# A change to a kernel

A Trainium2 kernel in raw Bass. Each change is traced through the code before it is run; then its result is given, and at the end why.

## The inputs

From the reference program:

~~~python
kernel_name = 'mk_prb_d1_jaxref_r4_14a4fa'
~~~

The reference program's inputs, by name, type and shape:

~~~text
L0_attn_x: float32 [1, 4096, 256]
L0_attn_in_proj_w: float32 [1024, 256]
L0_attn_conv_w: float32 [512, 1, 4]
L0_attn_conv_b: float32 [512]
L0_attn_x_proj_w: float32 [544, 512]
L0_attn_dt_proj_w: float32 [512, 512]
L0_attn_dt_proj_b: float32 [512]
L0_attn_A_log: float32 [512, 16]
L0_attn_D: float32 [512]
L0_attn_out_proj_w: float32 [256, 512]
L0_ffn_gate_w: float32 [256, 8]
L0_ffn_w1: float32 [8, 256, 1024]
L0_ffn_w2: float32 [8, 1024, 256]
~~~

## The kernel

This version passes the check below. Parts that the changes do not touch are left out, as marked.

~~~python
from contextlib import ExitStack
import numpy as np
import concourse.bass as bass
from concourse import mybir
ALU = mybir.AluOpType
ACT = mybir.ActivationFunctionType
F32 = mybir.dt.float32
F32R = mybir.dt.float32r
I32 = mybir.dt.int32
AX_X = mybir.AxisListType.X
P = 128
L = 4096
D = 256
KD = D // P
DI = 512
CT = DI // P
S = 16
TAPS = 4
T = 256
NCH = L // T
TT = T // P
NT = L // P
SQ = 4
NQ = S // SQ
STEPS = CT * NQ
E = 8
F = 1024
FT = F // P
HF = F // 2
SLOTS = 72
GROUPS = NCH // 2
GS = 2 * STEPS
GM = SLOTS // (GROUPS - 2)
H_AT = [0, 4, 7, 10, 12, 14, 16, 19, 22, 26, 28, 30]
X_AT = (2, 3)
OUT_AT = 5
Z_AT = (6, 7)
DELTA_AT = (8, 10)
BC_AT = 11
CONV_AT = 3
SILU_AT = 7
SOFTPLUS_AT = 11
DX_AT = 13
CHOOSE_AT = 5
SCATTER_AT = (8, 28)
FOLD_FROM = GS - 4
AHEAD = 2
EPS = 1e-5
SP_CUT = 30.0
PJ_X, PJ_OUT, PJ_Z, PJ_DT, PJ_BC, PJ_SPREAD = 8, 10, 11, 13, 15, 16
PJ_HEAD = 15
def pj_index(J, r):
    if isinstance(J, int) and J == 0 and r < PJ_OUT:
        return PJ_HEAD + r
    if isinstance(J, int) and J >= NCH - 1 and r == PJ_OUT:
        return PJ_HEAD - 1 + 24 * (NCH - 1) + PJ_X + J - (NCH - 1)
    return PJ_HEAD - 1 + 24 * J + r
def pj_ahead(J, r):
    if isinstance(J, int) and J == 0:
        return {PJ_X: 0, PJ_X + 1: 1, PJ_Z: 2, PJ_Z + 1: 3, PJ_DT: 4, PJ_DT + 1: 5, PJ_BC: 6}.get(r, r - PJ_SPREAD + 7)
    return pj_index(J - 1, r)
def spread_use(J, q, i):
    if q < 2:
        return pj_ahead(J, PJ_SPREAD + 4 * q + i)
    return pj_index(J, 4 * (q - 2) + i)
def wait(eng, sem, value):
    if isinstance(value, int) and value <= 0:
        return
    eng.wait_ge(sem, value)
def mamba_moe_kernel(nc, x, in_wT, conv_w, conv_b, xp_w, bc_wT, dt_wT, dt_b, A_log, D_skip, out_wT,
                     gate_w, w1, w2, out):
    with ExitStack() as ctx:
        def sb(name, shape, dt=F32):
            return ctx.enter_context(nc.sbuf_tensor(name, shape, dt))
        def sem(name):
            return ctx.enter_context(nc.semaphore(name))
        xnT_d = nc.dram_tensor("xnT_d", [NCH, P, KD * T], F32, kind="Internal").ap()
        rows_d = nc.dram_tensor("rows_d", [(SLOTS + 8) * P, D], F32, kind="Internal").ap()
        yrows_d = nc.dram_tensor("yrows_d", [SLOTS * P, D], F32, kind="Internal").ap()
        mix_d = nc.dram_tensor("mix_d", [L, D], F32, kind="Internal").ap()
        w2s = sb("w2s", [P, E * FT * D])
        w1s = sb("w1s", [P, 3, KD, HF])
        w_in = sb("w_in", [P, KD, 2 * DI])
        w_dt = sb("w_dt", [P, CT, DI])
        w_bc = sb("w_bc", [P, CT, P])
        w_out = sb("w_out", [P, CT, D])
        ident = sb("ident", [P, P])
        pick = sb("pick", [P, 2 * S], F32R)
        a_neg = sb("a_neg", [P, CT, S])
        cw = sb("cw", [P, CT, TAPS])
        cb = sb("cb", [P, CT])
        dtb = sb("dtb", [P, CT])
        dskip = sb("dskip", [P, CT])
        gw = sb("gw", [P, KD, E])
        bc = sb("bc", [P, 2, S, T])
        xnT = sb("xnT", [P, KD, T])
        xres = sb("xres", [P, TT, D])
        xraw = sb("xraw", [P, CT, TAPS - 1 + T])
        xin = sb("xin", [P, 2, CT, T])
        delta = sb("delta", [P, 2, CT, T])
        dx = sb("dx", [P, 2, CT, T])
        gz = sb("gz", [P, 2, CT, T])
        u = sb("u", [P, 2, SQ * T])
        prod = sb("prod", [P, 2, SQ * T])
        half = sb("half", [P, 4, SQ * T // 2])
        carry = sb("carry", [P, CT, S])
        bcr = sb("bcr", [P, T], F32R)
        xs = sb("xs", [P, 3, D])
        xsT = sb("xsT", [P, KD, P])
        hT = sb("hT", [P, FT, P])
        pos = sb("pos", [P, 2, NT], I32)
        wgt = sb("wgt", [P, 2, NT])
        slot_e = sb("slot_e", [P, SLOTS + AHEAD], I32)
        xc = dx
        xnT_all = w2s[:, 0:L * KD].rearrange("p (j k t) -> p j k t", k=KD, t=T)
        xn_all = w2s[:, L * KD:].rearrange("p (n d) -> p n d", d=D)
        xw_tmp = delta.rearrange("p a c t -> p (a c t)").rearrange("p (c j) -> p c j", c=CT)
        dtw_tmp = dx.rearrange("p a c t -> p (a c t)").rearrange("p (c j) -> p c j", c=CT)
        w1s_flat = w1s.rearrange("p r k f -> p (r k f)")
        hT_flat = hT.rearrange("p f n -> p (f n)")
        zeros = w1s_flat[:, 0:8 * D]
        stats = w1s_flat[:, 8 * D:8 * D + 6 * NT].rearrange("p (n k) -> p n k", k=6)
        mv = w1s_flat[:, 9 * D:9 * D + 2 * NT].rearrange("p (n k) -> p n k", k=2)
        rstd = w1s_flat[:, 10 * D:10 * D + NT]
        ends_sum = w1s_flat[:, 11 * D:11 * D + SLOTS]
        fin = w1s_flat.rearrange("p (b d) -> p b d", d=D)
        upper = half[:, 0, 0:P]
        ones = half[:, 0, P:2 * P]
        pickf = half[:, 1, 64:96]
        em8i = half[:, 1, 96:104].bitcast(I32)
        em8 = half[:, 1, 104:112]
        sloti = half[:, 1, 112:112 + SLOTS].bitcast(I32)
        slotf = half[:, 1, 192:192 + SLOTS]
        small = [half[:, 1, 272 + 32 * i:304 + 32 * i] for i in range(6)]
        e8 = [half[:, 1, 464 + 8 * i:472 + 8 * i] for i in range(6)]
        hs = ctx.enter_context(nc.psum_tensor("hs", [P, 2, SQ * T], F32))
        ysum = ctx.enter_context(nc.psum_tensor("ysum", [P, 512], F32))
        pj = ctx.enter_context(nc.psum_tensor("pj", [P, 512], F32))
        m0 = ctx.enter_context(nc.psum_tensor("m0", [P, 512], F32))
        m1 = ctx.enter_context(nc.psum_tensor("m1", [P, 512], F32))
        def bank(m, what):
            return (m0, m1)[(m + (what == 1)) % 2]
        def hs_bank(J):
            return hs[:, J // 2 % 2, 512 * (J % 2):512 * (J % 2) + 512]
        w_merge, w_first, w_load, w2_load, x_load = sem("w_merge"), sem("w_first"), sem("w_load"), sem("w2_load"), [sem(f"x_load{i}") for i in range(8)]
        zero_ready, zero_stored = sem("zero_ready"), sem("zero_stored")
# ... lines 147 to 157 left out
        y_skip, gated = sem("y_skip"), sem("gated")
        pj_full, pj_free = sem("pj_full"), sem("pj_free")
        xnT_in, xres_in, mix_out = sem("xnT_in"), sem("xres_in"), sem("mix_out")
        halo_ready, conv_t, conv_done, xin_ready = (
# ... lines 162 to 179 left out
        N_W = 10
        N_CONST = 6
        def shared_u(g, kk):
            return isinstance(g, int) and g == 0 and SCATTER_AT[0] <= kk < SCATTER_AT[1] and kk % 2 == 1
        block = ctx.enter_context(nc.Block())
        @block.sync
        def _(sp):
# ... lines 187 to 197 left out
            def load_xnT(J):
                nc.sync.dma_start(xnT[:].rearrange("p k t -> p (k t)"),
                                  xnT_d[bass.ds(J, 1), :, :].rearrange("o p n -> (o p) n")).then_inc(xnT_in, 16)
            def expert_of(slot):
                return sp.value_load(slot_e[0:1, bass.ds(slot, 1)], min_val=0, max_val=E - 1)
            def load_w1(e, hf, ring):
                nc.sync.dma_start(w1s[:, ring].rearrange("p k f -> p (k f)"),
                                  w1[bass.ds(2 * e + hf, 1), :, :].rearrange("o p n -> (o p) n")).then_inc(w1_in[ring], 16)
            def load_rows(slot, ring):
                nc.sync.dma_start(xs[:, ring, :], rows_t[bass.ds(slot, 1), :, :].rearrange("o p d -> (o p) d")
                                  ).then_inc(xs_in[ring], 16)
            def load_w2(e):
                nc.sync.dma_start(w2s[:, e * FT * D:(e + 1) * FT * D], w2[e]).then_inc(w2_load, 16)
            def load_mix(n):
                b = n % 4
                sp.wait_ge(mix_out, 16 * (n // TT + 1))
                if n == 0:
                    for r in range(3):
                        sp.wait_ge(w1_in[r], 16 * (2 * SLOTS // 3 + 1))
                    sp.wait_ge(h_full, 2 * SLOTS + 2)
                wait(sp, fin_out[b], 16 * (n // 4))
                nc.sync.dma_start(fin[:, 3 * b, :], mix_t[:, n, :]).then_inc(mix_in[b], 16)
            def store_out(n):
                sp.wait_ge(fin_ready, n + 1)
                src = fin[:, 3 * (n % 4), :] if n < NT - TT else xres[:, n % TT, :]
                nc.sync.dma_start(out_t[:, n, :], src).then_inc(fin_out[n % 4], 16)
# ... lines 224 to 227 left out
            def body(g, first=False, last=False):
                blocks = not (first or last)
                for kk in range(GS):
                    ci, k = kk // STEPS, kk % STEPS
                    J = 2 * g + ci
                    if k == 8 and not last:
                        sp.wait_ge(pj_full, pj_index(J, PJ_Z + 1) + 1)
                        load_xnT(J + 2)
                    if k == 7:
                        if not (first and ci == 0):
                            sp.wait_ge(pj_free, pj_index(J, PJ_OUT) + 1)
                            nc.sync.dma_start(mix_t[:, bass.ds(TT * (J - 1), TT), :], xres[:]).then_inc(mix_out, 16)
                    if k == 10:
# ... lines 241 to 265 left out
            def block_loads(g, kk, m):
                slot = GM * (g - 1) + m
                if kk == H_AT[m]:
                    e, e_next = expert_of(slot + 1), expert_of(slot + 2)
                    sp.wait_ge(h_full, 2 * slot + 3)
                    load_w1(e, 1, (2 * m + 3) % 3)
                    sp.wait_ge(h_full, 2 * slot + 4)
                    load_w1(e_next, 0, (2 * m + 4) % 3)
            def block_rows(g, kk, m):
                slot = GM * (g - 1) + m
                if kk == H_AT[m]:
                    sp.wait_ge(ys_out[(m + 2) % 3], 16 * (4 * (g - 1) + (m + 2) // 3 + 1))
                    load_rows(slot + 2, (m + 2) % 3)
            def store_block(g, kk, m):
                slot = GM * (g - 1) + m
                if kk == min(H_AT[m] + 2, GS - 1):
                    sp.wait_ge(y_ready, slot + 2)
                    nc.sync.dma_start(yrows_t[bass.ds(slot, 1), :, :].rearrange("o p d -> (o p) d"),
                                      xs[:, m % 3, :]).then_inc(ys_out[m % 3], 16)
# ... lines 285 to 297 left out
        def _(pool):
# ... lines 299 to 315 left out
            def scatter(n, c):
                nc.gpsimd.indirect_dma_start(
                    out=rows_d, out_offset=bass.IndirectOffsetOnAxis(ap=pos[:, c, n:n + 1], axis=0),
                    in_=xn_all[:, n, :], in_offset=None).then_inc(scattered, 16)
            def gather(n):
                b = n % 4
                wait(pool, fin_ready, n - 3)
                for c in range(2):
                    nc.gpsimd.indirect_dma_start(
                        out=fin[:, 3 * b + 1 + c, :], out_offset=None, in_=yrows_d,
                        in_offset=bass.IndirectOffsetOnAxis(ap=pos[:, c, n:n + 1], axis=0)).then_inc(pick_in[b], 16)
            def make_u(g, kk):
                states = SQ // 2 if shared_u(g, kk) else SQ
                ci, k = kk // STEPS, kk % STEPS
                J, c, q = 2 * g + ci, k // NQ, k % NQ
                K = GS * g + kk
                if k == 0:
                    pool.wait_ge(dx_ready, J + 1)
                if c == 0:
                    pool.wait_ge(pj_free, spread_use(J, q, 1) + 1)
                wait(pool, scan_done, K - 1)
                nc.gpsimd.tensor_tensor(
                    u[:, kk % 2, 0:states * T].rearrange("p (s t) -> p s t", s=states),
                    dx[:, ci, c, :].unsqueeze(1).broadcast_to([P, states, T]),
                    bc[:, 0, SQ * q:SQ * q + states, :], ALU.mult).then_inc(u_done, 1)
            def halve(g, kk):
                K = GS * g + kk
                pool.wait_ge(mul_done, K + 1)
                if not (isinstance(K, int) and K < GS):
                    pool.wait_ge(sum_done, K - 3)
                nc.gpsimd.tensor_tensor(half[:, kk % 4, :], prod[:, kk % 2, 0:SQ * T // 2],
                                        prod[:, kk % 2, SQ * T // 2:SQ * T], ALU.add).then_inc(half_done, 1)
            def quarter(g, kk):
                pool.wait_ge(half_done, GS * g + kk - FOLD_FROM + 1)
                nc.gpsimd.tensor_tensor(half[:, kk % 4, 0:T], half[:, kk % 4, 0:T], half[:, kk % 4, T:2 * T],
                                        ALU.add).then_inc(quarter_done, 1)
            def gate(g, ci, c):
                J = 2 * g + ci
                if c == 0:
                    pool.wait_ge(z_ready, J + 1)
                pool.wait_ge(y_skip, CT * J + c + 1)
                nc.gpsimd.tensor_tensor(gz[:, ci % 2, c, :], xin[:, ci % 2, c, :], gz[:, ci % 2, c, :],
                                        ALU.mult).then_inc(gated, 1)
            def body(g, first=False, last=False):
                for kk in range(GS):
                    before = (g, kk - 1) if kk > 0 else (g - 1, GS - 1)
                    folded = not ((last and kk > 0) or (first and kk - 1 < FOLD_FROM))
                    if folded:
                        halve(*before)
                    if not (first or last) and kk % 4 == 3:
                        gate(g, (kk - 7) // STEPS, (kk // 4 - 1) % CT)
                    if not (last and kk == GS - 1):
                        make_u(g if kk < GS - 1 else g + 1, (kk + 1) % GS)
                    if folded:
                        quarter(*before)
                    if (first or last) and kk % 4 == 1 and not (first and kk == 1):
                        gate(g, (kk - 5) // STEPS, (kk // 4 - 1) % CT)
                    if first and SCATTER_AT[0] <= kk < SCATTER_AT[1]:
# ... lines 374 to 393 left out
        def _(act):
            def load(dst, src, s=w_load):
                nc.scalar.dma_start(dst, src).then_inc(s, 16)
# ... lines 397 to 409 left out
            def copy_T(J):
                act.wait_ge(head_T, J + 1)
                nc.scalar.activation(xnT_all[:, J].rearrange("p k t -> p (k t)"), hs_bank(J), ACT.Copy
                                     ).then_inc(head_Tcopy, 1)
            def copy_wm(jt):
                act.wait_ge(wm_full, jt + 1)
                nc.scalar.activation(w_dt[:, jt, :], (m0, m1)[jt % 2][:], ACT.Copy).then_inc(wm_free, 1)
            def copy_x(J, pair):
                act.wait_ge(pj_full, pj_ahead(J, PJ_X + pair) + 1)
                if pair == 0:
                    act.wait_ge(halo_ready, J + 1)
                nc.scalar.activation(xraw[:, 2 * pair:2 * pair + 2, TAPS - 1:],
                                     pj[:].rearrange("p (c t) -> p c t", c=2), ACT.Copy).then_inc(pj_free, 1)
            def copy_z(J, ci, pair):
                act.wait_ge(pj_full, pj_ahead(J, PJ_Z + pair) + 1)
                nc.scalar.activation(gz[:, ci, 2 * pair:2 * pair + 2, :],
                                     pj[:].rearrange("p (c t) -> p c t", c=2), ACT.Copy).then_inc(pj_free, 1)
            def silus(J, ci):
                act.wait_ge(pj_free, pj_ahead(J, PJ_Z + 1) + 1)
                nc.scalar.activation(gz[:, ci], gz[:, ci], ACT.Silu).then_inc(z_ready, 1)
                for c in range(CT):
                    act.wait_ge(conv_done, CT * J + c + 1)
                    nc.scalar.activation(xin[:, ci, c, :], xc[:, ci, c, :], ACT.Silu,
                                         bias=cb[:, c:c + 1]).then_inc(xin_ready, 1)
                nc.scalar.preload_act_table_set("natural_log_exp_and_others")
            def softplus(J, par):
                act.wait_ge(sp_min, J + 1)
                nc.scalar.activation(xc[:, par], xc[:, par], ACT.Exp).then_inc(sp_exp, 1)
                act.wait_ge(sp_exp, J + 1)
                nc.scalar.activation(xc[:, par], xc[:, par], ACT.Ln, bias=1.0).then_inc(sp_ln, 1)
            def spread_copy(J, q, i, first=False):
                act.wait_ge(pj_full, spread_use(J, q, i) + 1)
                if i == 0 and not first:
                    act.wait_ge(u_done, STEPS * (J - 1) + STEPS - NQ + q + 1)
                    act.wait_ge(mul_done, STEPS * (J - 1) + STEPS - NQ + q + 1)
                s0 = SQ * q + 2 * (i % 2)
                nc.scalar.activation(bc[:, i // 2, s0:s0 + 2, :].rearrange("p s t -> p (s t)"),
                                     pj[:], ACT.Copy).then_inc(pj_free, 1)
            def gelu(slot, m, hf):
                if hf == 0:
                    act.wait_ge(y_full, slot + 1)
                act.wait_ge(h_full, 2 * slot + hf + 3)
                nc.scalar.activation(hT[:, 4 * hf:4 * hf + 4, :].rearrange("p f n -> p (f n)"),
                                     bank(m, hf)[:], ACT.Gelu_apprx_tanh).then_inc(h_act, 1)
            def decay(g, kk):
                ci, k = kk // STEPS, kk % STEPS
                J, c, q = 2 * g + ci, k // NQ, k % NQ
                if k == 0:
                    act.wait_ge(delta_ready, J + 1)
                wait(act, mul_done, GS * g + kk - 1)
                for s in range(SQ):
                    ins = nc.scalar.activation(hs[:, kk % 2, s * T:(s + 1) * T], delta[:, ci, c, :], ACT.Exp,
                                               scale=a_neg[:, c, SQ * q + s:SQ * q + s + 1])
                ins.then_inc(exp_done, 1)
            copy_wm(0)
            copy_wm(1)
            act.wait_ge(var_ready, 1)
            nc.scalar.activation(small[1], small[0], ACT.Sqrt).then_inc(root_ready, 1)
            copy_wm(2)
            copy_wm(3)
            copy_T(0)
            copy_x(0, 0)
            copy_T(1)
            copy_x(0, 1)
            copy_T(2)
            copy_z(0, 0, 0)
            copy_T(3)
            copy_z(0, 0, 1)
            act.wait_ge(w_load, 16 * N_W)
            silus(0, 0)
            for J in range(4, 8):
                copy_T(J)
            nc.scalar.activation(a_neg[:], a_neg[:], ACT.Exp).then_inc(a_exp, 1)
            for J in range(8, 12):
                copy_T(J)
            softplus(0, 0)
            for i in range(8):
                if i < 4:
                    copy_T(12 + i)
                spread_copy(0, i // 4, i % 4, True)
                if i == 3:
                    act.wait_ge(a_ready, 1)
                    decay(0, 0)
            def body(g, first=False, last=False):
                for kk in range(GS):
                    ci, k = kk // STEPS, kk % STEPS
                    J = 2 * g + ci
                    if not (last and kk == GS - 1):
                        decay(g if kk < GS - 1 else g + 1, (kk + 1) % GS)
                    if first and kk == CHOOSE_AT + 1:
                        act.wait_ge(gap_ready, 1)
                        nc.scalar.activation(small[3], small[3], ACT.Exp).then_inc(gap_exp, 1)
                    prep = not (last and ci == 1)
                    if prep:
                        if k in X_AT:
                            copy_x(J + 1, X_AT.index(k))
                        if k in Z_AT:
                            copy_z(J + 1, 1 - ci, Z_AT.index(k))
                        if k == SILU_AT:
                            silus(J + 1, 1 - ci)
                        if k == SOFTPLUS_AT:
                            softplus(J + 1, 1 - ci)
                    m = H_AT.index(kk) if not (first or last) and kk in H_AT else None
                    for i in range(4):
                        if i == 1 and m is not None:
                            nc.scalar.preload_act_table_set("gelu_apprx_tanh_and_others")
                        if k < 2:
                            spread_copy(J, 2 + k, i, first and ci == 0)
                        if prep and k >= 14:
                            spread_copy(J + 1, k - 14, i)
                        if i == 1 and m is not None:
                            gelu(GM * (g - 1) + m, m, 0)
                    if m is not None:
                        gelu(GM * (g - 1) + m, m, 1)
                        nc.scalar.preload_act_table_set("natural_log_exp_and_others")
            act.sem_inc(h_act, 2)
            body(0, first=True)
            with act.Fori(1, GROUPS - 1) as g:
                body(g)
            body(GROUPS - 1, last=True)
        @block.vector
        def _(dve):
            nc.vector.memset(xraw[:, :, 0:TAPS - 1], 0.0).then_inc(halo_ready, 1)
            dve.wait_ge(const_ready, N_CONST)
            nc.vector.tensor_copy(pick[:], pickf).then_inc(pick_ready, 1)
            nc.vector.tensor_copy(em8, em8i)
            nc.vector.tensor_copy(slotf, sloti)
            for n in range(NT + 2):
                if n < NT:
                    if n % 4 == 0:
                        dve.wait_ge(x_load[n // 4], 16)
                    nc.vector.bn_stats(stats[:, n, :], xn_all[:, n, :]).then_inc(stats_done, 1)
                if n >= 2:
                    dve.wait_ge(stats_done, n - 1)
                    nc.vector.bn_aggr(mv[:, n - 2, :], stats[:, n - 2, :]).then_inc(mean_done, 1)
            count = [0]
            def then(ins):
                count[0] += 1
                ins.then_inc(rt, 1)
                dve.wait_ge(rt, count[0])
            dve.wait_ge(mean_done, NT)
            nc.vector.tensor_scalar(small[0], mv[:, :, 1], EPS, None, ALU.add).then_inc(var_ready, 1)
            dve.wait_ge(root_ready, 1)
            then(nc.vector.reciprocal(small[2], small[1]))
            then(nc.vector.tensor_tensor(small[3], small[2], small[2], ALU.mult))
            then(nc.vector.tensor_tensor(small[3], small[3], small[0], ALU.mult))
            then(nc.vector.tensor_scalar(small[3], small[3], -0.5, 1.5, ALU.mult, ALU.add))
            then(nc.vector.tensor_tensor(rstd, small[2], small[3], ALU.mult))
            with dve.Fori(0, NT // 4) as i:
                for j in range(4):
                    row = xn_all[:, bass.ds(4 * i + j, 1), :].rearrange("p o d -> p (o d)")
                    nc.vector.tensor_scalar(row, row, mv[:, bass.ds(4 * i + j, 1), 0:1].rearrange("p o k -> p (o k)"),
                                            rstd[:, bass.ds(4 * i + j, 1)], ALU.subtract, ALU.mult
                                            ).then_inc(xn_ready, 1)
            def v(i):
                return w1s_flat[:, D * i:D * i + NT * E].rearrange("p (n e) -> p n e", e=E)
            lg = m1[:, 0:NT * E].rearrange("p (n e) -> p n e", e=E)
            shape = [P, NT, E]
            em8_b = em8.unsqueeze(1).broadcast_to(shape)
            def over_e(a):
                return a.unsqueeze(2).broadcast_to(shape)
            best, pick1, second, pick2 = small[0], v(2), small[1], v(4)
            def choose():
                dve.wait_ge(zero_stored, 16 * (SLOTS // 8 + 1))
                dve.wait_ge(gate_done, NT)
                then(nc.vector.tensor_reduce(best, lg, AX_X, ALU.max))
                then(nc.vector.tensor_tensor(v(0), lg, over_e(best), ALU.is_equal))
                then(nc.vector.tensor_tensor(v(1), v(0), em8_b, ALU.mult))
                then(nc.vector.tensor_reduce(small[2], v(1), AX_X, ALU.min))
                then(nc.vector.tensor_tensor(pick1, em8_b, over_e(small[2]), ALU.is_equal))
                then(nc.vector.scalar_tensor_tensor(out=v(3), in0=pick1, scalar=-3.0e38, in1=lg, op0=ALU.mult, op1=ALU.add))
                then(nc.vector.tensor_reduce(second, v(3), AX_X, ALU.max))
                then(nc.vector.tensor_tensor(v(0), v(3), over_e(second), ALU.is_equal))
                then(nc.vector.tensor_tensor(v(1), v(0), em8_b, ALU.mult))
                then(nc.vector.tensor_reduce(small[2], v(1), AX_X, ALU.min))
                then(nc.vector.tensor_tensor(pick2, em8_b, over_e(small[2]), ALU.is_equal))
                nc.vector.tensor_tensor(v(5), pick1, pick2, ALU.add).then_inc(mask_ready, 1)
                nc.vector.tensor_tensor(small[3], second, best, ALU.subtract).then_inc(gap_ready, 1)
            def place():
                dve.wait_ge(gap_exp, 1)
                then(nc.vector.tensor_scalar(small[4], small[3], 1.0, None, ALU.add))
                then(nc.vector.reciprocal(wgt[:, 0, :], small[4]))
                nc.vector.tensor_tensor(wgt[:, 1, :], small[3], wgt[:, 0, :], ALU.mult)
                dve.wait_ge(prefix_ready, 1)
                below = m0[:, 0:256].rearrange("p (n e) -> p n e", e=E)
                total = m0[:, 256:512].rearrange("p (n e) -> p n e", e=E)
                for e in range(E):
                    ins = nc.vector.tensor_tensor_scan(v(6)[:, :, e], ones[:, 0:NT], total[:, :, e], 0.0, ALU.mult, ALU.add)
                then(ins)
                then(nc.vector.tensor_tensor(v(7), v(6), total, ALU.subtract))
                then(nc.vector.tensor_tensor(v(7), v(7), below, ALU.add))
                then(nc.vector.tensor_scalar(e8[0].bitcast(I32), v(6)[:, NT - 1, :], float(P - 1), None, ALU.add))
                then(nc.vector.tensor_scalar(e8[1].bitcast(I32), e8[0].bitcast(I32), 7, None, ALU.arith_shift_right))
                then(nc.vector.tensor_copy(e8[2], e8[1].bitcast(I32)))
                then(nc.vector.tensor_tensor_scan(e8[3], ones[:, 0:E], e8[2], 0.0, ALU.mult, ALU.add))
                then(nc.vector.tensor_tensor(e8[4], e8[3], e8[2], ALU.subtract))
                then(nc.vector.tensor_scalar(e8[5], e8[4], float(P), None, ALU.mult))
                then(nc.vector.tensor_tensor(v(7), v(7), e8[5].unsqueeze(1).broadcast_to(shape), ALU.add))
                for c, one in ((0, pick1), (1, pick2)):
                    then(nc.vector.tensor_tensor(v(0), one, v(7), ALU.mult))
                    then(nc.vector.tensor_reduce(small[2], v(0), AX_X, ALU.add))
                    then(nc.vector.tensor_copy(pos[:, c, :], small[2]))
                ends = hT_flat[:, 0:SLOTS * E].rearrange("p (n e) -> p n e", e=E)
                then(nc.vector.tensor_tensor(ends, slotf.unsqueeze(2).broadcast_to([P, SLOTS, E]),
                                             e8[3].unsqueeze(1).broadcast_to([P, SLOTS, E]), ALU.is_ge))
                then(nc.vector.tensor_reduce(ends_sum, ends, AX_X, ALU.add))
                nc.vector.memset(slot_e[:, SLOTS:], 0)
                nc.vector.tensor_scalar(slot_e[:, 0:SLOTS], ends_sum, float(E - 1), None, ALU.min
                                        ).then_inc(route_ready, 1)
            def conv(J, par, c, first=False):
                if c % 2 == 0:
                    dve.wait_ge(pj_free, pj_ahead(J, PJ_X + c // 2) + 1)
                if first:
                    dve.wait_ge(wm_full, CT)
                    dve.wait_ge(w_load, 16 * N_W)
                nc.vector.tensor_scalar(xc[:, par, c, :], xraw[:, c, 0:T], cw[:, c, 0:1], None, ALU.mult
                                        ).then_inc(conv_t, 1)
                for tap in range(1, TAPS):
                    dve.wait_ge(conv_t, 3 * CT * J + 3 * c + tap)
                    ins = nc.vector.scalar_tensor_tensor(out=xc[:, par, c, :], in0=xraw[:, c, tap:tap + T],
                                                         scalar=cw[:, c, tap:tap + 1], in1=xc[:, par, c, :],
                                                         op0=ALU.mult, op1=ALU.add)
                    ins.then_inc(conv_done if tap == TAPS - 1 else conv_t, 1)
                if c == CT - 1:
                    nc.vector.tensor_copy(xraw[:, :, 0:TAPS - 1], xraw[:, :, T:T + TAPS - 1]).then_inc(halo_ready, 1)
            def copy_delta(J, ci, pair):
                dve.wait_ge(pj_full, pj_ahead(J, PJ_DT + pair) + 1)
                for j in range(2):
                    c = 2 * pair + j
                    ins = nc.vector.tensor_scalar(delta[:, ci, c, :], pj[:, T * j:T * j + T], dtb[:, c:c + 1], None,
                                                  ALU.add)
                ins.then_inc(pj_free, 1)
            def cut(J, ci):
                dve.wait_ge(pj_free, pj_ahead(J, PJ_DT + 1) + 1)
                nc.vector.tensor_scalar(xc[:, ci], delta[:, ci], SP_CUT, None, ALU.min).then_inc(sp_min, 1)
            def split_bc(J):
                dve.wait_ge(pj_full, pj_ahead(J, PJ_BC) + 1)
                nc.vector.tensor_copy(bcr[:], pj[:, 0:T]).then_inc(bcr_round, 1)
                dve.wait_ge(bcr_round, J + 1)
                ins = nc.vector.tensor_tensor(bcr[2 * S:4 * S, :], pj[2 * S:4 * S, 0:T],
                                              bcr[2 * S:4 * S, :].bitcast(F32), ALU.subtract)
                ins.then_inc(pj_free, 1)
            def finish_delta(J, ci):
                dve.wait_ge(sp_ln, J + 1)
                nc.vector.tensor_tensor(delta[:, ci], delta[:, ci], xc[:, ci], ALU.max).then_inc(delta_ready, 1)
                dve.wait_ge(delta_ready, J + 1)
                nc.vector.tensor_tensor(dx[:, ci], delta[:, ci], xin[:, ci], ALU.mult).then_inc(dx_ready, 1)
                if isinstance(J, int):
                    dve.wait_ge(dx_ready, J + 1)
            def skip_term(g, ci, c):
                J = 2 * g + ci
                dve.wait_ge(sum_done, STEPS * J + NQ * c + NQ)
                nc.vector.scalar_tensor_tensor(out=xin[:, ci % 2, c, :], in0=xin[:, ci % 2, c, :], scalar=dskip[:, c:c + 1],
                                               in1=ysum[:, 0:T], op0=ALU.mult, op1=ALU.add).then_inc(y_skip, 1)
            def add_experts(n):
                b = n % 4
                if n < NT - TT:
                    acc = fin[:, 3 * b, :]
                    dve.wait_ge(mix_in[b], 16 * (n // 4 + 1))
                else:
                    acc = xres[:, n % TT, :]
                    dve.wait_ge(pj_free, pj_index(NCH, PJ_OUT) + 1)
                dve.wait_ge(pick_in[b], 32 * (n // 4 + 1))
                nc.vector.scalar_tensor_tensor(out=acc, in0=fin[:, 3 * b + 1, :], scalar=wgt[:, 0, n:n + 1], in1=acc,
                                               op0=ALU.mult, op1=ALU.add).then_inc(fin_half, 1)
                dve.wait_ge(fin_half, n + 1)
                nc.vector.scalar_tensor_tensor(out=acc, in0=fin[:, 3 * b + 2, :], scalar=wgt[:, 1, n:n + 1], in1=acc,
                                               op0=ALU.mult, op1=ALU.add).then_inc(fin_ready, 1)
            def copy_xsT(slot, m):
                dve.wait_ge(xsT_full, slot + 1)
                dve.wait_ge(h_full, 2 * slot + 2)
                nc.vector.tensor_copy(xsT[:].rearrange("p k n -> p (k n)"), bank(m, 'T')[:, 0:KD * P]).then_inc(xsT_ready, 1)
            def copy_y(slot, m):
                dve.wait_ge(y_full, slot + 2)
                nc.vector.tensor_copy(xs[:, m % 3, :], bank(m, 'y')[:, 0:D]).then_inc(y_ready, 1)
            def add_x(J):
                dve.wait_ge(pj_full, pj_index(J + 1, PJ_OUT) + 1)
                dve.wait_ge(xres_in, 16 * (J + 1))
                ins = nc.vector.tensor_tensor(xres[:].rearrange("p n d -> p (n d)"), pj[:],
                                              xres[:].rearrange("p n d -> p (n d)"), ALU.add)
                ins.then_inc(pj_free, 1)
            for c in range(CT):
                conv(0, 0, c, c == 0)
            dve.wait_ge(a_exp, 1)
            nc.vector.tensor_scalar(a_neg[:], a_neg[:], -1.0, None, ALU.mult).then_inc(a_ready, 1)
            copy_delta(0, 0, 0)
            copy_delta(0, 0, 1)
            cut(0, 0)
            split_bc(0)
            finish_delta(0, 0)
            def body(g, first=False, last=False):
                blocks = not (first or last)
                for kk in range(GS):
                    ci, k = kk // STEPS, kk % STEPS
                    J, c, q = 2 * g + ci, k // NQ, k % NQ
                    K = GS * g + kk
                    prep = not (last and ci == 1)
                    at_zero = first and ci == 0
                    if shared_u(g, kk):
                        if c == 0:
                            dve.wait_ge(pj_free, spread_use(J, q, 1) + 1)
                        nc.vector.tensor_tensor(
                            u[:, kk % 2, SQ * T // 2:].rearrange("p (s t) -> p s t", s=SQ // 2),
                            dx[:, ci, c, :].unsqueeze(1).broadcast_to([P, SQ // 2, T]),
                            bc[:, 0, SQ * q + SQ // 2:SQ * q + SQ, :], ALU.mult).then_inc(own_u, 1)
                        dve.wait_ge(own_u, len([i for i in range(kk + 1) if shared_u(g, i)]))
                    dve.wait_ge(exp_done, K + 1)
                    dve.wait_ge(u_done, K + 1)
                    if not at_zero:
                        dve.wait_ge(carry_saved, K - STEPS + 1)
                    for s in range(SQ):
                        h = hs[:, kk % 2, s * T:(s + 1) * T]
                        start = 0.0 if at_zero else carry[:, c, SQ * q + s:SQ * q + s + 1]
                        ins = nc.vector.tensor_tensor_scan(h, h, u[:, kk % 2, s * T:(s + 1) * T], start, ALU.mult, ALU.add)
                    ins.then_inc(scan_done, 1)
                    for m in range(GM - 1):
                        if blocks and kk == H_AT[m] + 2:
                            copy_y(GM * (g - 1) + m, m)
                    if (first or last) and kk % 4 == 1 and not (first and kk == 1):
                        skip_term(g, (kk - 5) // STEPS, (kk // 4 - 1) % CT)
                    if blocks and kk % 4 == 3:
                        skip_term(g, (kk - 7) // STEPS, (kk // 4 - 1) % CT)
                    dve.wait_ge(scan_done, K + 1)
                    nc.vector.tensor_copy(carry[:, c, SQ * q:SQ * q + SQ],
                                          hs[:, kk % 2, :].rearrange("p (s t) -> p s t", s=SQ)[:, :, T - 1]
                                          ).then_inc(carry_saved, 1)
                    if c == 0:
                        dve.wait_ge(pj_free, spread_use(J, q, 3) + 1)
                    if blocks or (first and kk - 2 >= FOLD_FROM) or (last and kk < 2):
                        dve.wait_ge(half_done, K - 1 - FOLD_FROM)
                    else:
                        wait(dve, sum_done, K - 1)
                    nc.vector.tensor_tensor(prod[:, kk % 2, :], hs[:, kk % 2, :],
                                            bc[:, 1, SQ * q:SQ * q + SQ, :].rearrange("p s t -> p (s t)"),
                                            ALU.mult).then_inc(mul_done, 1)
                    if first and kk == CHOOSE_AT:
                        choose()
                    if first and kk == CHOOSE_AT + 1:
                        place()
                    if blocks and kk + 1 in H_AT:
                        copy_xsT(GM * (g - 1) + H_AT.index(kk + 1), H_AT.index(kk + 1))
                    if kk == GS - 1 and not last:
                        copy_xsT(GM * g, 0)
                    if k == OUT_AT and not at_zero:
                        add_x(J - 1)
                    if prep:
                        if CONV_AT <= k < CONV_AT + CT:
                            conv(J + 1, 1 - ci, k - CONV_AT)
                        if k in DELTA_AT:
                            copy_delta(J + 1, 1 - ci, DELTA_AT.index(k))
                        if k == DELTA_AT[1]:
                            cut(J + 1, 1 - ci)
                        if k == BC_AT:
                            split_bc(J + 1)
                        if k == DX_AT:
                            finish_delta(J + 1, 1 - ci)
                    if last and kk >= 3:
                        add_experts(kk - 3)
                    if blocks and kk == GS - 1:
                        copy_y(GM * (g - 1) + GM - 1, GM - 1)
            dve.sem_inc(y_ready, 1)
            body(0, first=True)
            with dve.Fori(1, GROUPS - 1) as g:
                body(g)
            body(GROUPS - 1, last=True)
            skip_term(GROUPS - 1, 1, CT - 1)
            add_x(NCH - 1)
            for n in range(GS - 3, NT):
                add_experts(n)
        @block.tensor
        def _(pe):
            def head_transpose(J):
                wait(pe, head_Tcopy, J - 3)
                for tt in range(TT):
                    pe.wait_ge(xn_ready, TT * J + tt + 1)
                    for kd in range(KD):
                        ins = nc.tensor.transpose(hs_bank(J)[:, kd * T + tt * P:kd * T + tt * P + P],
                                                  xn_all[:, TT * J + tt, kd * P:kd * P + P], ident[:])
                ins.then_inc(head_T, 1)
            def merge(jt):
                wait(pe, wm_free, jt - 1)
                for it in range(CT):
                    ins = nc.tensor.matmul((m0, m1)[jt % 2][:], xw_tmp[:, it, P * jt:P * jt + P], dtw_tmp[:, it, :],
                                           start=(it == 0), stop=(it == CT - 1))
                ins.then_inc(wm_full, 1)
            def logits(n):
                pe.wait_ge(head_Tcopy, n // TT + 1)
                if n == 0:
                    pe.wait_ge(wm_free, CT)
                for kd in range(KD):
                    ins = nc.tensor.matmul(m1[:, E * n:E * n + E], xnT_all[:, n // TT, kd, P * (n % TT):P * (n % TT) + P],
                                           gw[:, kd, :], start=(kd == 0), stop=(kd == KD - 1))
                ins.then_inc(gate_done, 1)
            def prefixes():
                pe.wait_ge(mask_ready, 1)
                mask = w1s_flat[:, 5 * D:5 * D + NT * E]
                nc.tensor.matmul(m0[:, 0:256], upper, mask, start=True, stop=True)
                nc.tensor.matmul(m0[:, 256:512], ones, mask, start=True, stop=True).then_inc(prefix_ready, 1)
            def in_proj(J, r, m):
                wait(pe, pj_free, pj_ahead(J, r))
                rows = xnT
                if isinstance(J, int) and J == 0:
                    rows = xnT_all[:, 0]
                elif m == 0:
                    pe.wait_ge(xnT_in, 16 * J)
                for j in range(2):
                    for kd in range(KD):
                        ins = nc.tensor.matmul(pj[:, T * j:T * j + T], w_in[:, kd, P * (m + j):P * (m + j + 1)],
                                               rows[:, kd, :], start=(kd == 0), stop=(kd == KD - 1))
                ins.then_inc(pj_full, 1)
            def delta_proj(J, ci, pair):
                wait(pe, pj_free, pj_ahead(J, PJ_DT + pair))
                if pair == 0:
                    pe.wait_ge(xin_ready, CT * (J + 1))
                for j in range(2):
                    e0 = P * (2 * pair + j)
                    for c in range(CT):
                        ins = nc.tensor.matmul(pj[:, T * j:T * j + T], w_dt[:, c, e0:e0 + P], xin[:, ci, c, :],
                                               start=(c == 0), stop=(c == CT - 1))
                ins.then_inc(pj_full, 1)
            def bc_proj(J, ci):
                wait(pe, pj_free, pj_ahead(J, PJ_BC))
                for c in range(CT):
                    ins = nc.tensor.matmul(pj[:, 0:T], w_bc[:, c, :], xin[:, ci, c, :],
                                           start=(c == 0), stop=(c == CT - 1))
                ins.then_inc(pj_full, 1)
            def spread(J, q, i):
                wait(pe, pj_free, spread_use(J, q, i))
                for j in range(2):
                    row = S * (i // 2) + SQ * q + 2 * (i % 2) + j
                    ins = nc.tensor.matmul(pj[:, T * j:T * j + T], pick[:, row:row + 1].broadcast_to([P, P]), bcr[:],
                                           start=True, stop=True)
                ins.then_inc(pj_full, 1)
            def out_proj(J, ci):
                wait(pe, pj_free, pj_index(J + 1, PJ_OUT))
                pe.wait_ge(gated, CT * (J + 1))
                for tt in range(TT):
                    for c in range(CT):
                        ins = nc.tensor.matmul(pj[:, D * tt:D * tt + D], gz[:, ci, c, P * tt:P * tt + P], w_out[:, c, :],
                                               start=(c == 0), stop=(c == CT - 1))
                ins.then_inc(pj_full, 1)
            def sum_states(g, kk, folded):
                K = GS * g + kk
# ... lines 853 to 865 left out
            def block_T(g, m):
                slot = GM * (g - 1) + m
                pe.wait_ge(xs_in[m % 3], 16 * (4 * (g - 1) + m // 3 + 1))
                pe.wait_ge(h_act, 2 * slot + 2)
                for kd in range(KD):
                    ins = nc.tensor.transpose(bank(m, 'T')[:, P * kd:P * kd + P], xs[:, m % 3, P * kd:P * kd + P], ident[:])
                ins.then_inc(xsT_full, 1)
# ... lines 873 to 888 left out
            def block_y(g, m, i, e):
                slot = GM * (g - 1) + m
                if i % 2 == 0:
                    pe.wait_ge(h_act, 2 * slot + 3 + i // 2)
                for f in (2 * i, 2 * i + 1):
                    ins = nc.tensor.matmul(bank(m, 'y')[:, 0:D], hT[:, f, :], w2s[:, bass.ds(e * (FT * D) + f * D, D)],
                                           start=(f == 0), stop=(f == FT - 1))
                if i == 3:
                    ins.then_inc(y_full, 1)
            def block_quarter(g, kk, i, e):
                for m in range(GM):
                    if kk == H_AT[m]:
                        block_h(g, m, i)
                    if kk == H_AT[m] + 1:
                        block_y(g, m, i, e)
# ... lines 904 to 929 left out
            pe.wait_ge(pick_ready, 1)
            pe.wait_ge(pj_free, pj_ahead(0, PJ_BC) + 1)
            for i in range(8):
                spread(0, i // 4, i % 4)
# ... lines 934 to 936 left out
            def body(g, first=False, last=False):
                blocks = not (first or last)
                for kk in range(GS):
                    ci, k = kk // STEPS, kk % STEPS
                    J = 2 * g + ci
                    prep = not (last and ci == 1)
                    e = None
                    if blocks:
# ... lines 945 to 949 left out
                    if blocks and kk + 1 in H_AT:
                        block_T(g, H_AT.index(kk + 1))
                    if kk == GS - 1 and not last:
                        block_T(g + 1, 0)
                    if prep and k in X_AT:
                        in_proj(J + 1, PJ_X + X_AT.index(k), 2 * X_AT.index(k))
                    if k == OUT_AT and not (first and ci == 0):
                        out_proj(J - 1, 1 - ci)
                    if prep and k in Z_AT:
                        in_proj(J + 1, PJ_Z + Z_AT.index(k), 4 + 2 * Z_AT.index(k))
                    if prep and k in DELTA_AT:
                        delta_proj(J + 1, 1 - ci, DELTA_AT.index(k))
                    if prep and k == BC_AT:
                        bc_proj(J + 1, 1 - ci)
                    for i in range(4):
                        if first and kk < 6:
                            logits(8 + 4 * kk + i)
                        if k < 2:
                            spread(J, 2 + k, i)
                        if prep and k >= 14:
                            spread(J + 1, k - 14, i)
                        if blocks:
# ... lines 972 to 999 left out
_INS = {
# ... lines 1001 to 1004 left out
def kernel(L0_attn_x, L0_attn_in_proj_w, L0_attn_conv_w, L0_attn_conv_b, L0_attn_x_proj_w, L0_attn_dt_proj_w,
# ... lines 1006 to 1019 left out
    aps = [nc.dram_tensor(k, shape, F32, kind="ExternalInput").ap() for k, shape in _INS.items()]
    out = nc.dram_tensor("out", (L, D), F32, kind="ExternalOutput").ap()
# ... lines 1022 to 1025 left out
~~~

## The check

Each version is built for the chip and then run in the instruction-level simulator with its race detector on. The run must end, and the outputs must be finite and agree with the reference within bounds. A version can fail by a data race, a semaphore race, a deadlock, NaN or inf, wrong values, a read of memory that it has not written, or a refusal by the build. The simulator fills memory that was never written with NaN and refuses most reads of bytes that still belong to an earlier tile. The race detector takes semaphore waits and drains, with what follows from them, as order. Queue order serves between TensorE's matmuls and transposes, except in the row-tile case below; on another engine it does not order a compute instruction's write after an earlier compute instruction's read, whatever the distance. It also counts as data races, when nothing orders them, two engines on one PSUM bank and 32-partition quadrant, reads included; two matmuls from different row tiles of one tiling mode into one bank and quadrant; and two Pool instructions in which different Q7 cores both read or both write the same 16 partitions, the cores being counted from each operand's start partition. A wait on an engine's compute instruction covers its earlier compute instructions. Most reads of SBUF or PSUM bytes last written under another tensor's name are refused, padding included.

## Change 1, to the kernel above

~~~diff
--- before.py
+++ after.py
@@ -43,6 +43,7 @@
 DX_AT = 13
 CHOOSE_AT = 5
 SCATTER_AT = (8, 28)
+ACT_COPIES = (0,1)
 FOLD_FROM = GS - 4
 AHEAD = 2
 EPS = 1e-5
@@ -513,9 +514,9 @@
                     for i in range(4):
                         if i == 1 and m is not None:
                             nc.scalar.preload_act_table_set("gelu_apprx_tanh_and_others")
-                        if k < 2:
+                        if k < 2 and i in ACT_COPIES:
                             spread_copy(J, 2 + k, i, first and ci == 0)
-                        if prep and k >= 14:
+                        if prep and k >= 14 and i in ACT_COPIES:
                             spread_copy(J + 1, k - 14, i)
                         if i == 1 and m is not None:
                             gelu(GM * (g - 1) + m, m, 0)
@@ -656,6 +657,11 @@
                 nc.vector.tensor_tensor(dx[:, ci], delta[:, ci], xin[:, ci], ALU.mult).then_inc(dx_ready, 1)
                 if isinstance(J, int):
                     dve.wait_ge(dx_ready, J + 1)
+            def spread_copy(J, q, i):
+                dve.wait_ge(pj_full, spread_use(J, q, i) + 1)
+                s0 = SQ * q + 2 * (i % 2)
+                nc.vector.tensor_copy(bc[:, i // 2, s0:s0 + 2, :].rearrange("p s t -> p (s t)"), pj[:]
+                                      ).then_inc(pj_free, 1)
             def skip_term(g, ci, c):
                 J = 2 * g + ci
                 dve.wait_ge(sum_done, STEPS * J + NQ * c + NQ)
@@ -722,6 +728,11 @@
                         start = 0.0 if at_zero else carry[:, c, SQ * q + s:SQ * q + s + 1]
                         ins = nc.vector.tensor_tensor_scan(h, h, u[:, kk % 2, s * T:(s + 1) * T], start, ALU.mult, ALU.add)
                     ins.then_inc(scan_done, 1)
+                    for i in range(4):
+                        if k < 2 and i not in ACT_COPIES:
+                            spread_copy(J, 2 + k, i)
+                        if prep and k >= 14 and i not in ACT_COPIES:
+                            spread_copy(J + 1, k - 14, i)
                     for m in range(GM - 1):
                         if blocks and kk == H_AT[m] + 2:
                             copy_y(GM * (g - 1) + m, m)
~~~

### Trace

1. The diff, hunk by hunk.
   - Constants: `ACT_COPIES = (0,1)` is new.
   - Scalar engine body: `spread_copy` now runs only for i in (0, 1), both for `k < 2` and for `k >= 14`.
   - Vector engine: a new `spread_copy(J, q, i)` waits on `pj_full`, copies `pj` into `bc[:, i // 2, s0:s0 + 2, :]` and increments `pj_free`. It has no `u_done` or `mul_done` wait.
   - Vector engine body: the copies for i = 2, 3 sit after the four scans of step kk and before `copy_y`, `skip_term`, the carry copy and the multiply.

2. Operands. `pj` is PSUM [P, 512] F32. The destination is `bc[:, 1, s0:s0+2, :]`, which is 2*256 = 512 F32 in SBUF. The Vector engine may read PSUM, only one input is in PSUM, and the copy is 512 to 512. The operands are legal and no space is added.

3. Does the `pj` handshake still count correctly? At J=1, k=0 there are four uses, r = 0..3. The Tensor engine's `spread` waits `pj_free` for the use number, writes and increments `pj_full`. The copier of that use waits `pj_full` at number+1 and increments `pj_free`. Scalar takes uses 0 and 1, Vector takes 2 and 3. Each increment is ordered behind the previous one through the Tensor engine, so two incrementing engines bring no ambiguity. No two engines hold the `pj` bank at once.

4. Is the write of `bc[:, 1, ...]` ordered after its old readers? The new copy has dropped `act.wait_ge(mul_done, STEPS * (J - 1) + STEPS - NQ + q + 1)`, and Vector queue order does not cover a write after a read. Take J+1 = 1, q = 0, at kk = 14. The last reader is the multiply of K = 12. Scalar's copy i = 0 waits `mul_done` >= 13 and then increments `pj_free`. Spread 1 waits for that, Scalar copies 1, spread 2 follows, and `pj_full` releases Vector. The chain carries the order. For J = 0, q = 2, 3 nothing has read these bytes yet.

5. Is the new data seen by its reader? The multiply at c = 0 keeps `dve.wait_ge(pj_free, spread_use(J, q, 3) + 1)`, now met by Vector's own copy. For q = 2 the copy is at k = 0 and the multiply at k = 2. The later c pass the same wait by program order. Pool and the shared `u` read only `bc[:, 0]`, still written by Scalar and guarded at use 1. Both are closed.

6. Can Scalar reach its copies 0 and 1 while Vector stands in step K before its multiply? `decay` for K+1 waits `mul_done` >= K, so multiplies 0..K-1 suffice. At k = 14 the copy wait is `mul_done` >= K-1. Scalar does not need Vector's current multiply.

7. Can the Tensor engine reach spreads 2 and 3 while Vector stands at the new copies? Its quarter loop issues, for each i, `spread(...)`, then under `if blocks:` work whose call is left out. `block_quarter` shows `block_h(g, m, i)` when `kk == H_AT[m]`, and it takes i, so it belongs to this loop.

   The steps with spreads are kk = 0, 1, 14..17, 30 and 31. `H_AT[5]` = 14 and `H_AT[6]` = 16 fall among them, with `H_AT[4]` = 12.

8. Banks at kk = 14, g = 1, m = 5. `bank(m, what)` gives index (m + (what == 1)) % 2. `gelu` reads `bank(5, 0)` = m1 for the first half and `bank(5, 1)` = m0 for the second. Block 4's output is `bank(4, 'y')` = m0, written by `block_y` at kk = 13 and read by `copy_y` at `kk == H_AT[4] + 2` = 14.

   So the second half of `block_h` for m = 5 overwrites m0 columns 0:512, while `copy_y(4)` reads m0 columns 0:256. The Trainium skill's PSUM page says a Tensor write and a Vector read on one bank and quadrant at once raise a collision, so a correct version must order them. The body of `block_h` is left out, but a passing version must hold those writes until after `copy_y(4)`. `dve.sem_inc(y_ready, 1)` before the loop fits a Tensor wait on the previous slot's copy.

9. Where does the second half begin? `block_y` uses tiles f = 2i, 2i+1 and waits `h_act` at `i // 2`, and `gelu` covers four f per half. Four quarters over eight tiles put the second half at i = 2, 3. The first of these comes before spread 3, which is issued in quarter i = 3.

10. The new Vector order at kk = 14 is: scans; `spread_copy(1, 0, 2)`; `spread_copy(1, 0, 3)`; then `copy_y(4, 4)`. Tensor order is: spread 2; second half of `block_h(5)` at i = 2; spread 3.
    - Vector's copy i = 2 completes after spread 2.
    - Vector's copy i = 3 waits for spread 3's `pj_full`.
    - Tensor stands in `block_h` i = 2 for `copy_y(4)`.
    - `copy_y(4)` stands behind copy i = 3 on Vector.

    The cycle is closed. Before the change Vector reached `copy_y(4)` straight after its scans, while Scalar did the four copies, so no cycle existed. At kk = 16 the same holds for m = 6 and `copy_y(5)`.

11. `skip_term` has also moved behind the copies at kk = 15 and 31 in blocks, and kk = 17 in the first body. A new sum group in `ysum` must wait for `y_skip`. Whether that adds an earlier cycle depends on where `sum_states` is called, which is left out, so nothing is claimed. It would be a hang as well.

12. Weighing. Data order and counts on `bc` and `pj` hold (steps 3 to 5). The cycle of step 10 lies on every schedule and is met at g = 1, kk = 14, the first looped group. The exact wait in `block_h` is unseen; the shared bank m0 forces some wait of that effect. The forecast is a deadlock among Vector, Tensor and then the rest.

Verdict before the run: it deadlocks (chance of passing: 5 in 100).

### Result

The version deadlocked.

~~~text
DeadlockException: Deadlock detected!
simulate(): machine quiescent with 11 timeline(s) still parked — deadlock:
  Core 0: DVE waits for PE, PE waits for DVE.
  The program has branches, so an instruction said to be still to come may never run.
  Core 0: DVE is stuck at I-4753 (TensorCopy, kernel.py:663): pj_full (Sem147) is 81 and must be >= 82. PE I-6508 (Matmult, kernel.py:851) adds 1 on each pass of its loop, and PE is stuck in that loop at I-7281; 81 more instructions would add to it.
  Core 0: PE is stuck at I-7281 (EventSemaphore, just before kernel.py:896): y_ready (Sem178) is 5 and must be >= 6. DVE I-4380 (TensorCopy, kernel.py:690) adds 1 on each pass of its loop, and DVE is stuck in that loop at I-4753; 11 more instructions would add to it.
  Core 0: PL is stuck at I-1663 (EventSemaphore, just before kernel.py:347): mul_done (Sem141) is 46 and must be >= 47. DVE I-4333 (TensorTensor, kernel.py:753) adds 1 on each pass of its loop, and DVE is stuck in th
~~~

## Trying a fix

Step 10 found it. DVE at `kernel.py:663` needs `pj_full` 82, which is `spread(3, 0, 3)` at kk = 14; PE just before line 896 needs `y_ready` 6, the increment of `copy_y(4, 4)`. The repair tried here lets DVE run `copy_y` before its spread copies, also at kk = 16 and 30.

~~~diff
--- before.py
+++ after.py
@@ -729,4 +729,7 @@
                         ins = nc.vector.tensor_tensor_scan(h, h, u[:, kk % 2, s * T:(s + 1) * T], start, ALU.mult, ALU.add)
                     ins.then_inc(scan_done, 1)
+                    for m in range(GM - 1):
+                        if blocks and kk == H_AT[m] + 2:
+                            copy_y(GM * (g - 1) + m, m)
                     for i in range(4):
                         if k < 2 and i not in ACT_COPIES:
@@ -734,7 +737,4 @@
                         if prep and k >= 14 and i not in ACT_COPIES:
                             spread_copy(J + 1, k - 14, i)
-                    for m in range(GM - 1):
-                        if blocks and kk == H_AT[m] + 2:
-                            copy_y(GM * (g - 1) + m, m)
                     if (first or last) and kk % 4 == 1 and not (first and kk == 1):
                         skip_term(g, (kk - 5) // STEPS, (kk // 4 - 1) % CT)
~~~

`copy_y(4, 4)` waits only for `block_y` of the step before, so `y_ready` reaches 6 and PE goes on to spread 3. The counts on `pj` stay as they were. The open risk is `skip_term`, still behind the copies at kk = 15 and 31: a left-out sum that waits for `y_skip` ahead of the spreads would hang. The first body passed kk = 17 in that same order, which makes this less likely. Chance of passing: 80 in 100.

The patched version passed the check.

The pass confirms that the order of `copy_y` and the spread copies was the fault, and that `skip_term` behind the copies does not hang; the patched version was not run on a chip. The patch cures the cycle. It adds no wait and keeps i = 2, 3 on Vector. The carry copy and the multiply still stand behind the copies. The list "kk = 15 and 31" leaves out kk = 1 and 17 of the last body.

## Why change 1 failed

Rule, from the code and the message: an in-order engine stops at its first unmet wait, so a wait must not stand ahead of an increment that its producer needs first. Before the change Scalar made these copies, and Vector reached `copy_y` behind its scans alone.

A chip would hang too: the waits can never be met, which the Trainium skill's page on debugging hangs lists as a usual cause.

The trace in hindsight. Step 10 decided it. Its call is misnumbered: at g = 1, kk = 14 the copies are `spread_copy(3, 0, 2)` and `spread_copy(3, 0, 3)`, since J + 1 = 3. Steps 8 and 9 inferred the wait in `block_h` from the shared bank m0, and the run shows a `y_ready` wait of that effect.

Step 7 leaves out two entries: `H_AT[0]` = 0 and `H_AT[11]` = 30 also fall on steps with spreads. `H_AT[4]` = 12, which it names with them, does not; it matters only because `copy_y(4, 4)` comes two steps later, at kk = 14. At kk = 30 `copy_y` of m = 10 stood behind the copies in the same way. For kk = 0 the copy of the last slot is already made at the end of the group before.

Step 5 is false in "now met by Vector's own copy" as a general statement: for J = 0, q = 0 and 1, Scalar's eight prologue copies meet that wait. Its conclusion stands.

Step 11's doubt is settled. The failing run had passed kk = 17 of the first body, and the patched version keeps `skip_term` behind the copies throughout and passes. The step's list also lacks kk = 1 and 17 of the last body.

To carry over. When a copy that waits on another engine is moved into an in-order engine's stream, list the increments that now stand behind it and check whether its producer waits for any of them before producing.
